# A change to a kernel

A Trainium2 kernel in raw Bass. Each change is traced through the code before it is run; then its result is given, and at the end why.

## The kernel

This version passes the check below. Parts that the changes do not touch are left out, as marked.

~~~python
import concourse.bass as bass
from concourse import mybir
from contextlib import ExitStack
def kernel_body(
    nc: bass.Bass,
    x: bass.AP,
    src: bass.AP,
    dst: bass.AP,
    edge_attr: bass.AP,
    edge_type: bass.AP,
    edge_weight: bass.AP,
    W1n: bass.AP,
# ... lines 13 to 27 left out
):
    f32 = mybir.dt.float32
    bf16 = mybir.dt.bfloat16
    i32 = mybir.dt.int32
    ALU = mybir.AluOpType
    ACT = mybir.ActivationFunctionType
    AX = mybir.AxisListType
    P = 128
    N, F = x.shape
    E, DE = edge_attr.shape
    R, B = w_comp.shape
    H = W1n.shape[1]
    SLOPE, EPS = 0.1, 1e-5
    assert F == 64 and H == P and DE * 4 == P and B == 4 and 2 * F == P
    NB = -(-N // P)
    LAST_ROWS = N - (NB - 1) * P
    PAIRS = NB // 2
    assert NB == 2 * PAIRS and PAIRS % 2 == 1
    J = 4
    ST = P * J
    FULL = E // ST
    TAIL_P = (E - FULL * ST) // J
    assert TAIL_P * J == E - FULL * ST and 0 < TAIL_P < P
    GROUP = 5
    BODY = 2 * GROUP
    BODIES = FULL // BODY
    assert FULL == BODY * BODIES
    TILES = FULL + 1
    AHEAD = 3
    RC = FULL // P
    R_REST = FULL - RC * P
    node_table = nc.dram_tensor("node_table", (NB * P, F), f32, kind="Internal").ap()
    node_table2 = nc.dram_tensor("node_table2", (NB * P, F), f32, kind="Internal").ap()
    def grouped(a):
        return a[0 : FULL * ST].rearrange("(g s p j) -> g p s j", s=GROUP, p=P, j=J)
    def rest(a):
        return a[FULL * ST : E].rearrange("(p j) -> p j", j=J)
    weight_flat = edge_weight.rearrange("e o -> (e o)")
    attr_groups = edge_attr[0 : FULL * ST, :].rearrange("(g s p j) k -> g p s (j k)", s=GROUP, p=P, j=J)
    attr_rest = edge_attr[FULL * ST : E, :].rearrange("(p j) k -> p (j k)", j=J)
    ctx = ExitStack()
    with ctx:
        def sb(name, shape, dt=f32):
            return ctx.enter_context(nc.sbuf_tensor(name, shape, dt))
        def pb(name, shape, dt=f32):
            return ctx.enter_context(nc.psum_tensor(name, shape, dt))
# ... lines 74 to 81 stand in the diff
        work_i = work[:, :].bitcast(i32)
        at_w = 2 * J * B * F
        is_rel = work[:, at_w : at_w + GROUP * J * R].rearrange("p (e r) -> p e r", r=R)
        at_w += GROUP * J * R
        coef_terms = work[:, at_w : at_w + GROUP * J * B * R].rearrange("p (e b r) -> p e b r", b=B, r=R)
        at_w += GROUP * J * B * R
        onehot_x = work[:, at_w : at_w + J * P].rearrange("p (j n) -> p j n", j=J)
        at_w += J * P
        onehot = work[:, at_w : at_w + 2 * J * P].rearrange("p (r j n) -> p r j n", r=2, j=J)
        dst_rows = work_i[:, 0 : RC * ST].rearrange("p (c e) -> p c e", c=RC)
        dst_rows_r = work_i[0:R_REST, RC * ST : (RC + 1) * ST]
        dst_rows_t = work_i[0:1, (RC + 1) * ST : (RC + 1) * ST + TAIL_P * J]
        at_w = (RC + 2) * ST
        b2e_parts = work[0:1, at_w : at_w + 3 * J * F // 2].bitcast(bf16).rearrange(
            "o (t j f) -> o t j f", t=3, j=J)
        rows = sb("rows", [P, BODY, J, F])
# ... lines 98 to 115 stand in the diff
        b1n_c = sb("b1n_c", [H, 1])
        b1n_low = sb("b1n_low", [H, 1])
        b2n_r = sb("b2n_r", [P, F])
        W1e_d = sb("W1e_d", [P, 2, P])
        W2e_d = sb("W2e_d", [P, P])
        b1e_c = sb("b1e_c", [P, 1])
        b1e_low = sb("b1e_low", [P, 1])
# ... lines 123 to 125 left out
        b2e_3 = sb("b2e_3", [3, J * F], bf16)
        ones_3 = sb("ones_3", [3, P], bf16)
# ... lines 128 to 133 left out
        basis = sb("basis", [P, 2, F])
        wcomp_r = sb("wcomp_r", [P, R, B])
        RCH = RC + 2
# ... lines 137 to 156 stand in the diff
        s_pool = sem("s_pool")
        s_zero = sem("s_zero")
        s_b2e = sem("s_b2e")
        s_b2e3 = sem("s_b2e3")
        s_setup = sem("s_setup")
        s_spans = sem("s_spans")
        s_bcast = sem("s_bcast")
        s_control = sem("s_control")
# ... lines 165 to 181 left out
        gathered = [[sem(f"gathered{l}_{u}") for u in range(BODY)] for l in range(2)]
        transposed = sem("transposed")
        attr_copied = sem("attr_copied")
        mm1_done = sem("mm1_done")
        low_ready = sem("low_ready")
        hid_ready = sem("hid_ready")
# ... lines 188 to 199 stand in the diff
        x_scattered = [sem(f"x_scattered{l}") for l in range(2)]
        x_added = [sem(f"x_added{l}") for l in range(2)]
        centered = sem("centered")
        squared = sem("squared")
        var_ready = sem("var_ready")
        std_ready = sem("std_ready")
# ... lines 206 to 210 left out
        def tile_of(i, u):
            return i * BODY + u
        def slot_of(u):
            return u % BODY
        def half_of(u):
            return (u % BODY) // GROUP
        def uses(i, u):
            return i + (u // BODY) + 1
        def const_loads(sp):
# ... lines 220 to 224 left out
            ld(W1n_d[0:F, 0, :], W1n)
            ld(W1n_d[F:P, 1, :], W1n)
            ld(W2n_s[:], W2n)
            ld(b1n_c[:], b1n.rearrange("(p o) -> p o", o=1))
            ld(b2n_r[:], b2n.rearrange("(o f) -> o f", o=1).to_broadcast([P, F]))
            for pr in range(2):
                for h in range(2):
                    at = (2 * pr + h) * DE
                    ld(W1e_d[at : at + DE, pr, h * F : h * F + F], W1e)
            ld(W2e_d[0:F, 0:F], W2e)
            ld(W2e_d[F:P, F:P], W2e)
            b1e_v = b1e.rearrange("(p o) -> p o", o=1)
            ld(b1e_c[0:F, :], b1e_v)
            ld(b1e_c[F:P, :], b1e_v)
            ld(b2e_f[:], b2e.rearrange("(o f) -> o f", o=1))
            ld(gamma_r[:], gamma.rearrange("(o f) -> o f", o=1).to_broadcast([P, F]))
            ld(beta_r[:], beta.rearrange("(o f) -> o f", o=1).to_broadcast([P, F]))
            ld(hbias_r[:], h_bias.rearrange("(o f) -> o f", o=1).to_broadcast([P, F]))
            ld(res_c[:], res_w.rearrange("(o f) -> o f", o=1).to_broadcast([P, 1]))
            ld(dp_c[:], dp_scale.rearrange("(o f) -> o f", o=1).to_broadcast([P, 1]))
            ld(basis[:], rel_basis.rearrange("(q b) i o -> (b i) q o", q=2))
# ... lines 246 to 251 left out
        NODE_STORES = PAIRS // 2 + 1
        MID_STORES = CHUNKS
        ALL_GATHERS = 16 * J
        @block.sync
        def _(sp):
# ... lines 257 to 262 left out
            sp.dma_start(x_sb[:, cut : NB - 1, :], x_main[:, cut:, :]).then_inc(s_rows, 16)
            sp.dma_start(x_sb[0:LAST_ROWS, NB - 1, :], x[(NB - 1) * P : N, :]).then_inc(s_rows, 16)
# ... lines 265 to 274 left out
            sp.dma_start(b2e_3[:], b2e_parts.rearrange("o t j f -> o t (j f)")).then_inc(s_b2e3, 16)
            def load_group(l, h, g):
# ... lines 277 to 282 left out
                if l == 0:
                    sp.dma_start(attr[:, h, :, :], attr_groups[g]).then_inc(attr_loaded[h], 16)
# ... lines 285 to 291 left out
            def load_tail(l):
                sp.dma_start(src_ix[0:TAIL_P, 0, 0:J], rest(src)).then_inc(src_loaded[l][0], 16)
                sp.dma_start(dst_ix[0:TAIL_P, 0, 0:J], rest(dst)).then_inc(dst_loaded[l][0], 16)
                if l == 0:
                    sp.dma_start(attr[0:TAIL_P, 0, 0, :], attr_rest).then_inc(attr_loaded[0], 16)
                else:
                    sp.dma_start(etype[0:TAIL_P, 0, 0:J], rest(edge_type)).then_inc(type_loaded[0], 16)
                    sp.dma_start(enorm[0:TAIL_P, 0, 0:J], rest(weight_flat)).then_inc(norm_loaded[0], 16)
            def layer_loads(l):
                with sp.Fori(0, BODIES - 1) as i:
                    for h in range(2):
                        sp.wait_ge(msg_ready[l], i * BODY + (h + 1) * GROUP)
                        load_group(l, h, i * 2 + (2 + h))
                sp.wait_ge(msg_ready[l], (BODIES - 1) * BODY + GROUP)
# ... lines 306 to 308 left out
            table_v = node_table[0 : (NB - 2) * P, :].rearrange("(i b p) f -> i p b f", b=4, p=P)
            with sp.Fori(0, PAIRS // 2) as i:
                sp.wait_ge(node_out, i * 2 + 2)
                sp.dma_start(table_v[i], xt_all[:, bass.ds(i * 4, 4), :]).then_inc(table_ready, 16)
            sp.wait_ge(node_out, PAIRS)
            sp.dma_start(
                node_table[(NB - 2) * P :, :].rearrange("(b p) f -> p b f", p=P), xt_all[:, NB - 2 :, :]
            ).then_inc(table_ready, 16)
            layer_loads(0)
            sp.wait_ge(msg_ready[0], TILES)
# ... lines 319 to 327 left out
            for c in range(CHUNKS2):
                sp.wait_ge(normed2, c + 1)
                lo, hi = c * CH2, min((c + 1) * CH2, NB - 1)
# ... lines 331 to 333 left out
            sp.dma_start(out[(NB - 1) * P : N, :], x_sb[0:LAST_ROWS, NB - 1, :]).then_inc(s_out, 16)
            sp.wait_ge(s_out, 16 * (CHUNKS2 + 1))
        @block.gpsimd
        def _(pool):
            nc.gpsimd.memset(W1n_d[:], 0.0).then_inc(s_zero, 1)
            nc.gpsimd.memset(W1e_d[:], 0.0).then_inc(s_zero, 1)
# ... lines 340 to 347 stand in the diff
            ).then_inc(s_pool, 1)
            nc.gpsimd.memset(ones_3[:], 1.0).then_inc(s_pool, 1)
            def stage(q, k):
                pool.wait_ge(s_rows, 16 * 5)
                nc.gpsimd.tensor_copy(
                    x_pair[:, k, :], x_sb[:, bass.ds(q * 2, 2), :].rearrange("p b f -> p (b f)")
# ... lines 354 to 363 left out
            nc.gpsimd.memset(acc0[:], 0.0).then_inc(s_pool, 1)
            nc.gpsimd.memset(acc1[:], 0.0).then_inc(s_pool, 1)
            def gather(l, i, u, slot_used=None):
                table = (node_table, node_table2)[l]
                if slot_used is not None:
                    pool.wait_ge(msg_ready[l], slot_used)
                if (u % GROUP) == 0:
                    pool.wait_ge(src_loaded[l][half_of(u)], uses(i, u) * 16)
                pool.sem_inc(gathers_begun, 1)
                for j in range(J):
                    col = (u % GROUP) * J + j
                    nc.gpsimd.indirect_dma_start(
                        rows[:, slot_of(u), j, :], None, table,
                        bass.IndirectOffsetOnAxis(ap=src_ix[:, half_of(u), col : col + 1], axis=0),
                    ).then_inc(gathered[l][slot_of(u)], 16)
            for l in range(2):
                ready, count = ((table_ready, 16 * NODE_STORES), (table2_ready, 16 * MID_STORES))[l]
                pool.wait_ge(ready, count)
                for u in range(BODY):
                    gather(l, 0, u)
                with pool.Fori(1, BODIES) as i:
                    for u in range(BODY):
                        gather(l, i, u, i * BODY + (u + 1 - BODY))
                gather(l, BODIES, 0, FULL + 1 - BODY)
        @block.scalar
        def _(act):
            act.wait_ge(s_const, 16 * CONST_LOADS)
            nc.scalar.mul(b1n_low[:], b1n_c[:], SLOPE).then_inc(s_setup, 1)
            nc.scalar.mul(b1e_low[:], b1e_c[:], SLOPE).then_inc(s_setup, 1)
            act.wait_ge(s_setup, 2)
            def node_copy(q):
                act.wait_ge(node_T, q + 1)
                nc.scalar.copy(attrT[:], ps_T[:]).then_inc(node_copied, 1)
# ... lines 397 to 403 stand in the diff
                for k in range(2):
                    node_copy(i * 2 + (k + 1))
                    node_lower(i * 2 + k, k)
            node_lower(PAIRS - 1, 0)
            def edge_copy(i, u):
                act.wait_ge(transposed, tile_of(i, u) + 1)
                nc.scalar.copy(attrT[:], ps_T[:]).then_inc(attr_copied, 1)
# ... lines 411 to 426 stand in the diff
            for u in range(BODY + 1):
                step(BODIES - 1, u)
            def square(k, count, cols):
                act.wait_ge(centered, count)
                nc.scalar.activation(work[:, cols], acc0[:, :, :].rearrange("p b f -> p (b f)")[:, cols],
# ... lines 432 to 438 stand in the diff
            for c in range(CHUNKS):
                for norm in range(2):
                    n += 1
                    cols, blocks = chunk(c, CH)
                    square(0, n, cols)
                    root(n, blocks)
            for c in range(CHUNKS2):
                n += 1
                cols, blocks = chunk(c, CH2)
                square(0, n, cols)
                root(n, blocks)
        @block.vector
        def _(dve):
            steps = [0]
            def link(ins):
# ... lines 454 to 461 stand in the diff
            link(nc.vector.tensor_tensor(scale_c[:], res_c[:], dp_c[:], ALU.mult))
            rest_of = b2e_f
            for t in range(3):
                part = b2e_parts[:, t, :, :]
                link(nc.vector.tensor_copy(part, rest_of[:].rearrange("o (j f) -> o j f", j=1).to_broadcast([1, J, F])))
                if t < 2:
                    link(nc.vector.tensor_copy(b2e_up[:], b2e_parts[:, t, 0, :]))
                    link(nc.vector.tensor_tensor(b2e_res[:], rest_of[:], b2e_up[:], ALU.subtract))
                    rest_of = b2e_res
            dve.sem_inc(s_b2e, 1)
            dve.wait_ge(s_rows, 16 * 5)
            for v, op in enumerate((ALU.min, ALU.max)):
# ... lines 474 to 493 stand in the diff
                nc.vector.tensor_tensor(
                    xt_all[:, bass.ds(q * 2, 2), :],
                    ps_o[k][:, 0 : 2 * F].rearrange("p (b f) -> p b f", b=2),
                    b2n_r[:].rearrange("p (o f) -> p o f", o=1).to_broadcast([P, 2, F]),
                    ALU.add,
                ).then_inc(node_out, 1)
            dve.wait_ge(s_b2e3, 16)
            node_hidden(0, 0)
            with dve.Fori(0, PAIRS // 2) as i:
                for k in range(2):
# ... lines 504 to 512 stand in the diff
                s = tile_of(i, u)
                nc.vector.tensor_tensor(
                    rel[:, h, :, :],
                    dst_ix[:, h, :].rearrange("p (s j) -> p s j", j=J),
# ... lines 517 to 610 stand in the diff
                return slice(c * n * F, (c + 1) * n * F), slice(c * n, (c + 1) * n)
            def by_block(ap, n):
                return ap.rearrange("p (b f) -> p b f", f=F)
            def over_features(ap, n):
                return ap.rearrange("p (b o) -> p b o", o=1).to_broadcast([P, n, F])
            def over_blocks(ap, n):
                return ap.rearrange("p (o f) -> p o f", o=1).to_broadcast([P, n, F])
            def center(c, n):
                cols, bl = blocks_of(c, n)
                o = by_block(o_all[:, cols], n)
                link(nc.vector.tensor_reduce(mean[:, bl], o, axis=AX.X, op=ALU.add))
                link(nc.vector.tensor_scalar(mean[:, bl], mean[:, bl], 1.0 / F, None, ALU.mult))
                nc.vector.tensor_tensor(o, o, over_features(mean[:, bl], n), ALU.subtract).then_inc(centered, 1)
            def variance(c, n, count):
                cols, bl = blocks_of(c, n)
                dve.wait_ge(squared, count)
                link(nc.vector.tensor_reduce(var[:, bl], by_block(work[:, cols], n), axis=AX.X, op=ALU.add))
                nc.vector.tensor_scalar(var[:, bl], var[:, bl], 1.0 / F, EPS, ALU.mult, ALU.add).then_inc(
                    var_ready, 1
                )
# ... lines 631 to 644 stand in the diff
                n_norm += 1
                variance(c, CH, n_norm)
                link(by_std(o, c, CH, n_norm, o))
                link(nc.vector.tensor_tensor(o, o, over_blocks(gamma_r[:], CH), ALU.mult))
                link(nc.vector.tensor_tensor(o, o, over_blocks(beta_r[:], CH), ALU.add))
                link(nc.vector.tensor_tensor(o_all[:, cols], o_all[:, cols], x_all[:, cols], ALU.add))
# ... lines 651 to 653 left out
                by_std(o, c, CH, n_norm, by_block(x_all[:, cols], CH)).then_inc(normed, 1)
            def coefficients(i, u, rows_p=P, cols=GROUP * J):
                h = half_of(u)
                dve.wait_ge(type_loaded[h], uses(i, u) * 16)
                link_l(nc.vector.tensor_tensor(
                    is_rel,
                    etype[:, h, :].rearrange("p (e o) -> p e o", o=1).to_broadcast([P, GROUP * J, R]),
                    iota_f[:].rearrange("p (o r) -> p o r", o=1).to_broadcast([P, GROUP * J, R]),
                    ALU.is_equal))
                dve.wait_ge(norm_loaded[h], uses(i, u) * 16)
                link_l(nc.vector.tensor_tensor(
                    is_rel, is_rel,
                    enorm[:, h, :].rearrange("p (e o) -> p e o", o=1).to_broadcast([P, GROUP * J, R]),
                    ALU.mult))
                link_l(nc.vector.tensor_tensor(
                    coef_terms,
# ... lines 670 to 677 stand in the diff
                ins.then_inc(s_link, 1)
# ... lines 679 to 685 stand in the diff
                    scaled[:, ring, :, :, :],
                    rows[:, slot_of(u), :, :].rearrange("p j (o f) -> p j o f", o=1).to_broadcast([P, J, B, F]),
                    coef[:, h, at : at + J, :].rearrange("p j (b o) -> p j b o", o=1).to_broadcast([P, J, B, F]),
                    ALU.mult,
                ).then_inc(msg_ready[1], 1)
            def prepare1(i, u, tail=False):
                if tail:
                    relative_tail(1)
                    coefficients(i, u)
# ... lines 695 to 717 stand in the diff
                o = by_block(o_all[:, cols], CH2)
                dve.wait_ge(transformed, c + 1)
                nc.vector.tensor_tensor(
                    o, by_block(ps_o[c % 2][:, 0 : CH2 * F], CH2), over_blocks(hbias_r[:], CH2), ALU.add
                ).then_inc(bias_added, 1)
                dve.wait_ge(bias_added, c + 1)
                link(nc.vector.scalar_tensor_tensor(
                    o_all[:, cols], o_all[:, cols], 0.0, x_all[:, cols], ALU.max, ALU.add))
                center(c, CH2)
                n_norm += 1
                variance(c, CH2, n_norm)
# ... lines 729 to 735 stand in the diff
                    rows_c = (P, R_REST, 1)[max(0, c - RC + 1)]
                    at = FULL if c == RCH - 1 else c * P
                    last = nc.tensor.matmul(
                        ps_agg[v][:, at : at + rows_c],
                        spans[0:rows_c, c, v : v + 1].to_broadcast([rows_c, P]),
                        ident[0:rows_c, 0:rows_c], start=True, stop=True,
                    )
            last.then_inc(s_bcast, 1)
            def node_transpose(q, k):
                pe.wait_ge(node_staged, q + 1)
                nc.tensor.transpose(ps_T[:], x_pair[:, k, :], ident[:]).then_inc(node_T, 1)
            def node_first(q, k):
# ... lines 748 to 754 stand in the diff
                pe.wait_ge(node_hid, q + 1)
                for b in range(2):
                    last = nc.tensor.matmul(
                        ps_o[k][:, b * F : (b + 1) * F], hid[:, k, b * P : (b + 1) * P], W2n_s[:],
                        start=True, stop=True,
                    )
                last.then_inc(node_mm2, 1)
# ... lines 762 to 777 left out
            further, k_reg, x_done = (pe.alloc_register(f"pe_{n}") for n in ("further", "k", "x_done"))
            def attr_transpose(i, u):
                if u % GROUP == 0:
                    pe.wait_ge(attr_loaded[half_of(u)], uses(i, u) * 16)
                nc.tensor.transpose(ps_T[:], attr[:, half_of(u), u % GROUP, :], ident[:]).then_inc(
                    transposed, 1
                )
            def edge_first(i, u):
# ... lines 786 to 802 stand in the diff
            def sum_by_target(l, hot, bank, ring):
# ... lines 804 to 810 stand in the diff
                    for j in range(J):
                        last = nc.tensor.matmul(
                            bank[:, pr * P : (pr + 1) * P],
                            scaled[:, ring, j, 2 * pr : 2 * pr + 2, :].rearrange("p b f -> p (b f)"),
# ... lines 815 to 841 stand in the diff
            pe.wait_ge(node_out, PAIRS)
# ... lines 843 to 861 stand in the diff
                    pe.wait_ge(bias_added, c - 1)
# ... lines 863 to 869 stand in the diff
_INS = ['x', 'src', 'dst', 'edge_attr_32', 'edge_type_8', 'edge_weight1', 'L0_gnn_W1n', 'L0_gnn_b1n', 'L0_gnn_W2n',
        'L0_gnn_b2n', 'L0_gnn_W1e', 'L0_gnn_b1e', 'L0_gnn_W2e', 'L0_gnn_b2e', 'L0_gnn_res_w', 'L0_gnn_dp_scale',
        'L0_gnn_gamma', 'L0_gnn_beta', 'L1_gnn_weight', 'L1_gnn_w_comp', 'L1_gnn_h_bias']
_OUTS = [((12500, 64), 'float32')]
def kernel(**inputs):
# ... lines 875 to 884 left out
    for i, (shape, dtype) in enumerate(_OUTS):
# ... lines 886 to 891 left out
~~~

## The check

Each version is built for the chip and then run in the instruction-level simulator with its race detector on. The run must end, and the outputs must be finite and agree with the reference within bounds. A version can fail by a data race, a semaphore race, a deadlock, NaN or inf, wrong values, a read of memory that it has not written, or a refusal by the build. The simulator fills memory that was never written with NaN and refuses most reads of bytes that still belong to an earlier tile.

## Change 1, to the kernel above

~~~diff
--- before.py
+++ after.py
@@ -74,8 +74,8 @@
         def sem(name):
             return ctx.enter_context(nc.semaphore(name))
         x_sb = sb("x_sb", [P, NB, F])
-        acc0 = sb("acc0", [P, NB, F])
-        acc1 = sb("acc1", [P, NB, 2, P])
+        acc0 = sb("acc0", [P, NB + 1, F])
+        acc1 = sb("acc1", [P, 2, (NB + 1) * P])
         work = sb("work", [P, NB * F])
         xt_all = work[:, :].rearrange("p (b f) -> p b f", f=F)
         scaled = work[:, 0 : 2 * J * B * F].rearrange("p (r j b f) -> p r j b f", r=2, j=J, b=B)
@@ -98,18 +98,20 @@
         attr = sb("attr", [P, 2, GROUP, J * DE])
         src_ix = sb("src_ix", [P, 2, GROUP * J], i32)
         dst_ix = sb("dst_ix", [P, 2, GROUP * J], i32)
-        etype = sb("etype", [P, 2, GROUP * J], i32)
-        enorm = sb("enorm", [P, 2, GROUP * J])
+        GJ = GROUP * J
+        attr_flat = attr[:, :, :, :].rearrange("p h s k -> p (h s k)")
+        etype = attr_flat[:, 0 : 2 * GJ].bitcast(i32).rearrange("p (h e) -> p h e", h=2)
+        enorm = attr_flat[:, 2 * GJ : 4 * GJ].rearrange("p (h e) -> p h e", h=2)
+        coef = attr_flat[:, 4 * GJ : (4 + 2 * B) * GJ].rearrange("p (h e b) -> p h e b", h=2, b=B)
         rel = sb("rel", [P, 2, GROUP, J])
         rel_x = sb("rel_x", [P, J])
-        x_pair = sb("x_pair", [P, 2, 2 * F])
+        x_pair = rows[:, 0, :, :].rearrange("p (k b) f -> p k (b f)", k=2)
         attrT = sb("attrT", [P, P])
         low = sb("low", [P, 2, 2 * P])
         hid = sb("hid", [P, 2, 2 * P])
-        msg = work[:, 0 : J * F].rearrange("p (j f) -> p j f", j=J)
-        coef = sb("coef", [P, 2, GROUP * J, B])
+        msg = work[:, 0 : 2 * J * F].rearrange("p (r j f) -> p r j f", r=2, j=J)
         ident = sb("ident", [P, P])
-        iota_i = sb("iota_i", [P, P], i32)
+        iota_i = work_i[:, NB * F - P : NB * F]
         iota_f = sb("iota_f", [P, R])
         W1n_d = sb("W1n_d", [P, 2, H])
         W2n_s = sb("W2n_s", [H, F])
@@ -137,20 +139,27 @@
         spans_i = sb("spans_i", [P, RCH, 2], i32)
         spans = sb("spans", [P, RCH, 2])
         base = sb("base", [P, TILES])
-        control = sb("control", [1, TILES, 2], i32)
+        control = sb("control", [1, TILES, 3], i32)
+        turn = work[:, 0:TILES]
+        turn_i = work_i[:, TILES : 2 * TILES]
+        block_i = work_i[0:1, 2 * TILES : 3 * TILES]
+        mask_hi = sb("mask_hi", [P, TILES], bf16)
+        mask_lo = sb("mask_lo", [P, TILES], bf16)
+        part_i = sb("part_i", [P, 1], i32)
+        part_f = sb("part_f", [P, 1])
         CH = 14
         CHUNKS = NB // CH
         CH2 = 7
         CHUNKS2 = NB // CH2
-        mean = sb("mean", [P, NB])
-        var = sb("var", [P, NB])
-        std = sb("std", [P, NB])
-        rstd = sb("rstd", [P, NB])
+        mean = low[:, 0, 0:NB]
+        var = low[:, 1, 0:NB]
         ps_T = pb("ps_T", [P, P])
-        ps_z = [pb(f"ps_z{k}", [P, 512]) for k in range(2)]
+        ps_z = pb("ps_z", [P, 512])
         ps_o = [pb(f"ps_o{k}", [P, 512]) for k in range(2)]
         ps_agg = [pb(f"ps_agg{k}", [P, 512]) for k in range(2)]
+        ps_x = pb("ps_x", [P, 512])
         ps_iota = pb("ps_iota", [P, 512])
+        node_z = [ps_z, ps_x]
         s_const = sem("s_const")
         s_x = sem("s_x")
         s_rows = sem("s_rows")
@@ -188,12 +197,10 @@
         mm2_done = sem("mm2_done")
         msg_ready = [sem("msg_ready"), sem("scaled_ready")]
         rel_ready = [sem(f"rel_ready{l}") for l in range(2)]
-        coef_ready = sem("coef_ready")
         rel_moved = [sem(f"rel_moved{l}") for l in range(2)]
         s_link = sem("s_link")
         gathers_begun = sem("gathers_begun")
         all_added = sem("all_added")
-        onehot_ready = [sem(f"onehot_ready{l}") for l in range(2)]
         scattered = [sem(f"scattered{l}") for l in range(2)]
         added = [sem(f"added{l}") for l in range(2)]
         x_onehot_ready = [sem(f"x_onehot_ready{l}") for l in range(2)]
@@ -340,8 +347,9 @@
             nc.gpsimd.memset(W2e_d[:], 0.0).then_inc(s_zero, 1)
             nc.gpsimd.memset(x_sb[:, NB - 1, :], 0.0).then_inc(s_zero, 1)
             nc.gpsimd.memset(ident[:], 0.0).then_inc(s_pool, 1)
-            nc.gpsimd.iota(iota_i[:], pattern=[[1, P]], base=0, channel_multiplier=0).then_inc(s_pool, 1)
-            pool.wait_ge(s_pool, 2)
+            nc.gpsimd.iota(iota_i, pattern=[[1, P]], base=0, channel_multiplier=0).then_inc(s_pool, 1)
+            nc.gpsimd.iota(part_i[:], pattern=[[0, 1]], base=0, channel_multiplier=1).then_inc(s_pool, 1)
+            pool.wait_ge(s_pool, 3)
             nc.gpsimd.affine_select(
                 out=ident[:], in_=ident[:], compare_op=ALU.not_equal, fill=1.0, base=0,
                 pattern=[[-1, P]], channel_multiplier=1,
@@ -397,7 +405,7 @@
             def node_lower(q, k):
                 act.wait_ge(node_mm1, q + 1)
                 nc.scalar.activation(
-                    low[:, k, :], ps_z[k][:, 0 : 2 * P], ACT.Identity, bias=b1n_low[:], scale=SLOPE
+                    low[:, k, :], node_z[k][:, 0 : 2 * P], ACT.Identity, bias=b1n_low[:], scale=SLOPE
                 ).then_inc(node_low, 1)
             node_copy(0)
             with act.Fori(0, PAIRS // 2) as i:
@@ -411,16 +419,18 @@
             def edge_lower(i, u):
                 act.wait_ge(mm1_done, tile_of(i, u) + 1)
                 nc.scalar.activation(
-                    low[:, 0, :], ps_z[0][:, 0 : 2 * P], ACT.Identity, bias=b1e_low[:], scale=SLOPE
+                    low[:, 0, :], ps_z[:, 0 : 2 * P], ACT.Identity, bias=b1e_low[:], scale=SLOPE
                 ).then_inc(low_ready, 1)
             def step(i, u, last=TILES):
-                if last is None or i * BODY + u + 1 < TILES:
-                    edge_lower(i, u + 1)
                 if last is None or i * BODY + u + 2 < TILES:
-                    edge_copy(i, u + 2)
+                    edge_lower(i, u + 2)
+                if last is None or i * BODY + u + 3 < TILES:
+                    edge_copy(i, u + 3)
             edge_copy(0, 0)
             edge_lower(0, 0)
             edge_copy(0, 1)
+            edge_lower(0, 1)
+            edge_copy(0, 2)
             with act.Fori(0, BODIES - 1) as i:
                 for u in range(BODY):
                     step(i, u, None)
@@ -432,7 +442,7 @@
                                      ACT.Square).then_inc(squared, 1)
             def root(count, blocks):
                 act.wait_ge(var_ready, count)
-                nc.scalar.activation(std[:, blocks], var[:, blocks], ACT.Sqrt).then_inc(std_ready, 1)
+                nc.scalar.activation(var[:, blocks], var[:, blocks], ACT.Sqrt).then_inc(std_ready, 1)
             def chunk(c, n):
                 return slice(c * n * F, (c + 1) * n * F), slice(c * n, (c + 1) * n)
             n = 0
@@ -454,8 +464,10 @@
                 steps[0] += 1
                 ins.then_inc(s_dve, 1)
                 dve.wait_ge(s_dve, steps[0])
-            dve.wait_ge(s_pool, 2)
-            nc.vector.tensor_copy(ps_iota[:, 0:P], iota_i[:])
+            dve.wait_ge(s_pool, 3)
+            for k in range(2):
+                nc.vector.tensor_copy(ps_iota[:, k * P : (k + 1) * P], iota_i)
+            nc.vector.tensor_copy(part_f[:], part_i[:])
             nc.vector.tensor_copy(iota_f[:], iota_i[:, 0:R])
             link(nc.vector.memset(spans_i[:], 0))
             dve.wait_ge(s_const, 16 * CONST_LOADS)
@@ -474,20 +486,26 @@
                 nc.vector.tensor_reduce(spans_i[:, 0:RC, v], dst_rows, axis=AX.X, op=op)
                 nc.vector.tensor_reduce(spans_i[0:R_REST, RC, v : v + 1], dst_rows_r, axis=AX.X, op=op)
                 link(nc.vector.tensor_reduce(spans_i[0:1, RC + 1, v : v + 1], dst_rows_t, axis=AX.X, op=op))
-            link(nc.vector.tensor_scalar(spans_i[:], spans_i[:], 7, None, ALU.logical_shift_right))
             link(nc.vector.tensor_copy(spans[:], spans_i[:]))
-            nc.vector.tensor_tensor(
-                spans[:, :, 1], spans[:, :, 1], spans[:, :, 0], ALU.subtract
-            ).then_inc(s_spans, 1)
+            link(nc.vector.tensor_tensor(spans_i[:, :, 1], spans[:, :, 1], spans[:, :, 0], ALU.subtract))
+            link(nc.vector.tensor_scalar(spans_i[:, :, 1], spans_i[:, :, 1], 7, None, ALU.logical_shift_right))
+            nc.vector.tensor_copy(spans[:, :, 1], spans_i[:, :, 1]).then_inc(s_spans, 1)
             dve.wait_ge(s_bcast, 1)
-            nc.vector.tensor_scalar(base[:], ps_agg[0][:, 0:TILES], float(P), None, ALU.mult)
-            nc.vector.tensor_copy(control[:, :, 0], ps_agg[0][0:1, 0:TILES])
-            nc.vector.tensor_copy(control[:, :, 1], ps_agg[1][0:1, 0:TILES]).then_inc(s_control, 1)
-            dve.wait_ge(s_control, 1)
+            nc.vector.tensor_copy(base[:], ps_agg[0][:, 0:TILES])
+            nc.vector.tensor_copy(control[:, :, 0], ps_agg[1][0:1, 0:TILES])
+            link(nc.vector.tensor_copy(turn_i, ps_agg[0][:, 0:TILES]))
+            link(nc.vector.tensor_scalar(block_i, turn_i[0:1, :], 7, None, ALU.logical_shift_right))
+            link(nc.vector.tensor_scalar(turn_i, turn_i, P - 1, None, ALU.bitwise_and))
+            link(nc.vector.tensor_copy(turn, turn_i))
+            nc.vector.tensor_copy(control[:, :, 2], block_i)
+            link(nc.vector.tensor_scalar(control[:, :, 1], turn[0:1, :], -1.0, float(P), ALU.mult, ALU.add))
+            dve.sem_inc(s_control, 1)
+            nc.vector.tensor_scalar(mask_hi[:], turn, part_f[:], None, ALU.is_le)
+            link(nc.vector.tensor_scalar(mask_lo[:], turn, part_f[:], None, ALU.is_gt))
             def node_hidden(q, k):
                 dve.wait_ge(node_low, q + 1)
                 nc.vector.scalar_tensor_tensor(
-                    hid[:, k, :], ps_z[k][:, 0 : 2 * P], b1n_c[:], low[:, k, :], ALU.add, ALU.max
+                    hid[:, k, :], node_z[k][:, 0 : 2 * P], b1n_c[:], low[:, k, :], ALU.add, ALU.max
                 ).then_inc(node_hid, 1)
             def node_store(q, k):
                 dve.wait_ge(node_mm2, q + 1)
@@ -504,9 +522,18 @@
                     node_hidden(i * 2 + (k + 1), 1 - k)
                     node_store(i * 2 + k, k)
             node_store(PAIRS - 1, 0)
-            first, further, k_reg, x_done = (
-                dve.alloc_register(f"dve_{n}") for n in ("first", "further", "k", "x_done")
+            window, further, rotation, first_block = (
+                [dve.alloc_register(f"dve_{name}{n}") for n in range(2)]
+                for name in ("window", "further", "rotation", "first_block")
             )
+            k_reg, x_done = (dve.alloc_register(f"dve_{n}") for n in ("k", "x_done"))
+            def span_of(l, i, u):
+                ring = u % 2
+                regs, cols = (
+                    ([further[ring], rotation[ring], first_block[ring]], slice(0, 3)),
+                    ([further[ring], window[ring]], slice(0, 2)),
+                )[l]
+                dve.reg_load(regs, control[0:1, bass.ds(tile_of(i, u), 1), cols].rearrange("p o v -> p (o v)"))
             def relative(l, i, u):
                 h = half_of(u)
                 dve.wait_ge(dst_loaded[l][h], uses(i, u) * 16)
@@ -517,94 +544,101 @@
                     base[:, bass.ds(s, GROUP)].rearrange("p (s o) -> p s o", o=1).to_broadcast([P, GROUP, J]),
                     ALU.subtract,
                 ).then_inc(rel_ready[l], 1)
+                dve.wait_ge(rel_ready[l], i * 2 + (u // GROUP) + 1)
             def relative_tail(l):
                 dve.wait_ge(dst_loaded[l][0], (BODIES + 1) * 16)
-                link(nc.vector.memset(rel[:, 0, 0, :], -1.0))
+                nc.vector.memset(rel[:, 0, 0, :], -1.0).then_inc(rel_ready[l], 1)
+                dve.wait_ge(rel_ready[l], BODIES * 2 + 1)
                 nc.vector.tensor_tensor(
                     rel[0:TAIL_P, 0, 0, :],
                     dst_ix[0:TAIL_P, 0, 0:J],
                     base[0:TAIL_P, FULL : FULL + 1].to_broadcast([TAIL_P, J]),
                     ALU.subtract,
                 ).then_inc(rel_ready[l], 1)
-            def one_hot(o, r, done, wait, count):
-                dve.wait_ge(wait, count)
-                nc.vector.tensor_tensor(
+                dve.wait_ge(rel_ready[l], BODIES * 2 + 2)
+            def one_hot(l, o, r, ring):
+                at = bass.ds(dve.snap(rotation[ring]), P) if l == 0 else slice(0, P)
+                return nc.vector.tensor_tensor(
                     o,
-                    ps_iota[:, 0:P].rearrange("p (o n) -> p o n", o=1).to_broadcast([P, J, P]),
+                    ps_iota[:, at].rearrange("p (o n) -> p o n", o=1).to_broadcast([P, J, P]),
                     r.rearrange("p (j o) -> p j o", o=1).to_broadcast([P, J, P]),
                     ALU.is_equal,
-                ).then_inc(done, 1)
-            def main_one_hot(l, i, u, ring):
-                group_no = i * 2 + (u // GROUP) + 1
-                one_hot(onehot[:, ring, :, :], rel[:, half_of(u), u % GROUP, :], onehot_ready[l],
-                        rel_ready[l], group_no)
-            def sums_at(l, blk):
-                if l == 0:
-                    return acc0[:, bass.ds(blk, 1), :].rearrange("p o f -> p (o f)")
-                return acc1[:, bass.ds(blk, 1), :, :].rearrange("p o q n -> p (o q n)")
-            width = (F, 2 * P)
+                )
+            def add_window(l, s, ring, k, bank):
+                if l == 1:
+                    w = dve.snap(window[ring])
+                    a = acc1[:, :, bass.ds(w + k * P, P)]
+                    return nc.vector.tensor_tensor(
+                        a, a, bank[:, 0 : 2 * P].rearrange("p (q n) -> p q n", q=2), ALU.add)
+                first = dve.snap(first_block[ring])
+                for b, mask in enumerate((mask_hi, mask_lo)):
+                    a = acc0[:, bass.ds(first + k + b, 1), :].rearrange("p o f -> p (o f)")
+                    last = nc.vector.scalar_tensor_tensor(
+                        a, bank[:, 0:F], mask[:, bass.ds(s, 1)], a, ALU.mult, ALU.add)
+                return last
             def add_sums(l, i, u, bank):
-                s = tile_of(i, u)
-                dve.wait_ge(added[l], s)
-                dve.wait_ge(scattered[l], s + 1)
-                a = sums_at(l, dve.snap(first))
-                nc.vector.tensor_tensor(a, a, bank[:, 0 : width[l]], ALU.add).then_inc(added[l], 1)
-            def extras(l, i, u, bank):
+                dve.wait_ge(scattered[l], tile_of(i, u) + 1)
+                add_window(l, tile_of(i, u), u % 2, 0, bank).then_inc(added[l], 1)
+            def extras(l, i, u):
                 s = tile_of(i, u)
                 dve.reg_mov(k_reg, 0)
-                with dve.While(lambda: dve.snap(k_reg) < dve.snap(further)):
-                    with_prev = rel[:, half_of(u), u % GROUP, :]
-                    dve.wait_ge(added[l], s + 1)
-                    nc.vector.tensor_scalar(with_prev, with_prev, float(P), None, ALU.subtract).then_inc(
-                        rel_moved[l], 1
-                    )
+                with dve.While(lambda: dve.snap(k_reg) < dve.snap(further[u % 2])):
+                    r = rel[:, half_of(u), u % GROUP, :]
+                    dve.wait_ge(added[l], s + 2)
                     dve.reg_add(x_done, x_done, 1)
-                    one_hot(onehot_x, with_prev, x_onehot_ready[l], rel_moved[l], dve.snap(x_done))
+                    nc.vector.tensor_scalar(r, r, float(P), None, ALU.subtract).then_inc(rel_moved[l], 1)
+                    dve.wait_ge(rel_moved[l], dve.snap(x_done))
+                    one_hot(l, onehot_x, r, u % 2).then_inc(x_onehot_ready[l], 1)
                     dve.wait_ge(x_scattered[l], dve.snap(x_done))
-                    a = sums_at(l, dve.snap(first) + dve.snap(k_reg) + 1)
-                    nc.vector.tensor_tensor(a, a, bank[:, 0 : width[l]], ALU.add).then_inc(x_added[l], 1)
+                    add_window(l, s, u % 2, dve.snap(k_reg) + 1, ps_x).then_inc(x_added[l], 1)
                     dve.wait_ge(x_added[l], dve.snap(x_done))
                     dve.reg_add(k_reg, k_reg, 1)
-            def spans_of(i, u):
-                dve.reg_load(
-                    [first, further],
-                    control[0:1, bass.ds(tile_of(i, u), 1), :].rearrange("p o v -> p (o v)"),
-                )
+            def main_one_hot(l, i, u):
+                if u > 0 or not (isinstance(i, int) and i == 0):
+                    dve.wait_ge(added[l], tile_of(i, u))
+                one_hot(l, onehot[:, u % 2, :, :], rel[:, half_of(u), u % GROUP, :], u % 2)
             def edge_hidden(i, u):
                 dve.wait_ge(low_ready, tile_of(i, u) + 1)
                 nc.vector.scalar_tensor_tensor(
-                    hid[:, 0, :], ps_z[0][:, 0 : 2 * P], b1e_c[:], low[:, 0, :], ALU.add, ALU.max
+                    hid[:, 0, :], ps_z[:, 0 : 2 * P], b1e_c[:], low[:, 0, :], ALU.add, ALU.max
                 ).then_inc(hid_ready, 1)
             def message(i, u):
                 dve.wait_ge(gathered[0][slot_of(u)], uses(i, u) * ALL_GATHERS)
                 dve.wait_ge(mm2_done, tile_of(i, u) + 1)
                 nc.vector.tensor_tensor(
-                    msg.rearrange("p j f -> p (j f)"),
-                    ps_o[0][:, 0 : J * F],
+                    msg[:, u % 2, :, :].rearrange("p j f -> p (j f)"),
+                    ps_o[u % 2][:, 0 : J * F],
                     rows[:, slot_of(u), :, :].rearrange("p j f -> p (j f)"),
                     ALU.mult,
                 ).then_inc(msg_ready[0], 1)
-            def step0(i, u, tail=False):
-                spans_of(i, u)
-                if tail and i * BODY + u == FULL:
+            def prepare0(i, u, tail=False):
+                span_of(0, i, u)
+                if tail:
                     relative_tail(0)
                 elif u % GROUP == 0:
                     relative(0, i, u)
-                main_one_hot(0, i, u, 0)
+                main_one_hot(0, i, u)
                 message(i, u)
-                if not (tail and i * BODY + u + 1 >= TILES):
-                    edge_hidden(i, u + 1)
-                add_sums(0, i, u, ps_agg[0])
-                extras(0, i, u, ps_agg[1])
-            dve.wait_ge(s_pool, 6)
+            def step0(i, u, last=None):
+                if last is None or u + 1 <= last:
+                    prepare0(i, u + 1, tail=(last is not None and u + 1 == last))
+                if last is None or u + 2 <= last:
+                    edge_hidden(i, u + 2)
+                add_sums(0, i, u, ps_agg[u % 2])
+                extras(0, i, u)
+            dve.wait_ge(s_pool, 7)
             dve.wait_ge(table_ready, 16 * NODE_STORES)
+            for l in range(2):
+                dve.sem_inc(added[l], 1)
             dve.reg_mov(x_done, 0)
             edge_hidden(0, 0)
+            edge_hidden(0, 1)
+            prepare0(0, 0)
             with dve.Fori(0, BODIES - 1) as i:
                 for u in range(BODY):
                     step0(i, u)
             for u in range(BODY + 1):
-                step0(BODIES - 1, u, tail=True)
+                step0(BODIES - 1, u, last=BODY)
             o_all = acc0[:, :, :].rearrange("p b f -> p (b f)")
             x_all = x_sb[:, :, :].rearrange("p b f -> p (b f)")
             def blocks_of(c, n):
@@ -631,14 +665,14 @@
             def by_std(o, c, n, count, target):
                 cols, bl = blocks_of(c, n)
                 dve.wait_ge(std_ready, count)
-                link(nc.vector.reciprocal(rstd[:, bl], std[:, bl]))
-                return nc.vector.tensor_tensor(target, o, over_features(rstd[:, bl], n), ALU.mult)
+                link(nc.vector.reciprocal(var[:, bl], var[:, bl]))
+                return nc.vector.tensor_tensor(target, o, over_features(var[:, bl], n), ALU.mult)
             n_norm = 0
             for c in range(CHUNKS):
                 cols, bl = blocks_of(c, CH)
                 o = by_block(o_all[:, cols], CH)
                 if c == 0:
-                    dve.wait_ge(added[0], TILES)
+                    dve.wait_ge(added[0], TILES + 1)
                 link(nc.vector.scalar_tensor_tensor(
                     o_all[:, cols], o_all[:, cols], scale_c[:], x_all[:, cols], ALU.mult, ALU.add))
                 center(c, CH)
@@ -670,8 +704,7 @@
                     is_rel.rearrange("p e (o r) -> p e o r", o=1).to_broadcast([P, GROUP * J, B, R]),
                     wcomp_r[:].rearrange("p r b -> p b r").rearrange("p (o b) r -> p o b r", o=1).to_broadcast([P, GROUP * J, B, R]),
                     ALU.mult))
-                nc.vector.tensor_reduce(coef[:, h, :, :], coef_terms, axis=AX.X, op=ALU.add).then_inc(
-                    coef_ready, 1)
+                link_l(nc.vector.tensor_reduce(coef[:, h, :, :], coef_terms, axis=AX.X, op=ALU.add))
             l_steps = dve.alloc_register("dve_link")
             dve.reg_mov(l_steps, 0)
             def link_l(ins):
@@ -679,7 +712,6 @@
                 dve.reg_add(l_steps, l_steps, 1)
                 dve.wait_ge(s_link, dve.snap(l_steps))
             def scale_rows(i, u, ring):
-                dve.wait_ge(coef_ready, i * 2 + (u // GROUP) + 1)
                 dve.wait_ge(gathered[1][slot_of(u)], uses(i, u) * ALL_GATHERS)
                 h, at = half_of(u), (u % GROUP) * J
                 nc.vector.tensor_tensor(
@@ -695,23 +727,25 @@
                 elif u % GROUP == 0:
                     relative(1, i, u)
                     coefficients(i, u)
-                main_one_hot(1, i, u, u % 2)
+                main_one_hot(1, i, u)
                 scale_rows(i, u, u % 2)
             def finish1(i, u):
-                spans_of(i, u)
                 add_sums(1, i, u, ps_agg[u % 2])
-                extras(1, i, u, ps_z[0])
+                extras(1, i, u)
+            link(nc.vector.tensor_copy(control[:, :, 1], base[0:1, :]))
             dve.reg_mov(x_done, 0)
             prepare1(0, 0)
             with dve.Fori(0, BODIES - 1) as i:
                 for u in range(BODY):
+                    span_of(1, i, u)
                     prepare1(i, u + 1)
                     finish1(i, u)
             for u in range(BODY + 1):
+                span_of(1, BODIES - 1, u)
                 if u < BODY:
                     prepare1(BODIES - 1, u + 1, tail=(u + 1 == BODY))
                 finish1(BODIES - 1, u)
-            dve.wait_ge(added[1], TILES)
+            dve.wait_ge(added[1], TILES + 1)
             nc.vector.memset(spans_i[0:1, 0, :], 0).then_inc(all_added, 1)
             for c in range(CHUNKS2):
                 cols, bl = blocks_of(c, CH2)
@@ -729,7 +763,7 @@
                 by_std(o, c, CH2, n_norm, by_block(x_all[:, cols], CH2)).then_inc(normed2, 1)
         @block.tensor
         def _(pe):
-            pe.wait_ge(s_pool, 4)
+            pe.wait_ge(s_pool, 5)
             pe.wait_ge(s_spans, 1)
             for v in range(2):
                 for c in range(RCH):
@@ -748,7 +782,7 @@
                 pe.wait_ge(node_copied, q + 1)
                 for b in range(2):
                     last = nc.tensor.matmul(
-                        ps_z[k][:, b * P : (b + 1) * P], W1n_d[:, b, :], attrT[:], start=True, stop=True
+                        node_z[k][:, b * P : (b + 1) * P], W1n_d[:, b, :], attrT[:], start=True, stop=True
                     )
                 last.then_inc(node_mm1, 1)
             def node_second(q, k):
@@ -786,17 +820,17 @@
                 pe.wait_ge(attr_copied, tile_of(i, u) + 1)
                 for pr in range(2):
                     last = nc.tensor.matmul(
-                        ps_z[0][:, pr * P : (pr + 1) * P], W1e_d[:, pr, :], attrT[:], start=True, stop=True
+                        ps_z[:, pr * P : (pr + 1) * P], W1e_d[:, pr, :], attrT[:], start=True, stop=True
                     )
                 last.then_inc(mm1_done, 1)
             def edge_second(i, u):
                 pe.wait_ge(hid_ready, tile_of(i, u) + 1)
                 nc.tensor.matmul(
-                    ps_o[0][:, 0 : J * F], ones_3[:], b2e_3[:], start=True, stop=False, skip_group_check=True
+                    ps_o[u % 2][:, 0 : J * F], ones_3[:], b2e_3[:], start=True, stop=False, skip_group_check=True
                 )
                 for pr in range(2):
                     last = nc.tensor.matmul(
-                        ps_o[0][:, pr * P : (pr + 1) * P], hid[:, 0, pr * P : (pr + 1) * P], W2e_d[:],
+                        ps_o[u % 2][:, pr * P : (pr + 1) * P], hid[:, 0, pr * P : (pr + 1) * P], W2e_d[:],
                         start=False, stop=(pr == 1), skip_group_check=True,
                     )
                 last.then_inc(mm2_done, 1)
@@ -804,7 +838,7 @@
                 if l == 0:
                     for j in range(J):
                         last = nc.tensor.matmul(
-                            bank[:, 0:F], hot[:, j, :], msg[:, j, :], start=(j == 0), stop=(j == J - 1)
+                            bank[:, 0:F], hot[:, j, :], msg[:, ring, j, :], start=(j == 0), stop=(j == J - 1)
                         )
                     return last
                 for pr in range(2):
@@ -815,27 +849,25 @@
                             hot[:, j, :], start=(j == 0), stop=(j == J - 1),
                         )
                 return last
-            def scatter(l, i, u, ring, bank, bank_x):
-                s = tile_of(i, u)
-                pe.reg_load(further, control[0:1, bass.ds(s, 1), 1:2].rearrange("p o v -> p (o v)"))
-                pe.wait_ge(onehot_ready[l], s + 1)
+            def scatter(l, i, u):
+                s, ring = tile_of(i, u), u % 2
+                pe.reg_load(further, control[0:1, bass.ds(s, 1), 0:1].rearrange("p o v -> p (o v)"))
                 pe.wait_ge(msg_ready[l], s + 1)
-                sum_by_target(l, onehot[:, ring, :, :], bank, ring).then_inc(scattered[l], 1)
+                sum_by_target(l, onehot[:, ring, :, :], ps_agg[ring], ring).then_inc(scattered[l], 1)
                 pe.reg_mov(k_reg, 0)
                 with pe.While(lambda: pe.snap(k_reg) < pe.snap(further)):
                     pe.reg_add(k_reg, k_reg, 1)
                     pe.reg_add(x_done, x_done, 1)
                     pe.wait_ge(x_onehot_ready[l], pe.snap(x_done))
-                    sum_by_target(l, onehot_x, bank_x, ring).then_inc(x_scattered[l], 1)
-            def step0(i, u, tail=False):
-                scatter(0, i, u, 0, ps_agg[0], ps_agg[1])
-                at = i * BODY + u if tail else 0
-                if at + 1 < TILES:
-                    edge_second(i, u + 1)
-                if at + 2 < TILES:
-                    edge_first(i, u + 2)
-                if at + 3 < TILES:
-                    attr_transpose(i, u + 3)
+                    sum_by_target(l, onehot_x, ps_x, ring).then_inc(x_scattered[l], 1)
+            def step0(i, u, last=None):
+                scatter(0, i, u)
+                if last is None or u + 2 <= last:
+                    edge_second(i, u + 2)
+                if last is None or u + 3 <= last:
+                    edge_first(i, u + 3)
+                if last is None or u + 4 <= last:
+                    attr_transpose(i, u + 4)
             pe.reg_mov(x_done, 0)
             pe.wait_ge(s_control, 1)
             pe.wait_ge(s_b2e3, 16)
@@ -843,19 +875,20 @@
             attr_transpose(0, 0)
             edge_first(0, 0)
             attr_transpose(0, 1)
-            edge_second(0, 0)
-            edge_first(0, 1)
-            attr_transpose(0, 2)
+            for u in range(2):
+                edge_second(0, u)
+                edge_first(0, u + 1)
+                attr_transpose(0, u + 2)
             with pe.Fori(0, BODIES - 1) as i:
                 for u in range(BODY):
                     step0(i, u)
             for u in range(BODY + 1):
-                step0(BODIES - 1, u, tail=True)
+                step0(BODIES - 1, u, last=BODY)
             pe.reg_mov(x_done, 0)
             with pe.Fori(0, BODIES) as i:
                 for u in range(BODY):
-                    scatter(1, i, u, u % 2, ps_agg[u % 2], ps_z[0])
-            scatter(1, BODIES, 0, 0, ps_agg[0], ps_z[0])
+                    scatter(1, i, u)
+            scatter(1, BODIES, 0)
             pe.wait_ge(all_added, 1)
             for c in range(CHUNKS2):
                 if c >= 2:
@@ -863,7 +896,7 @@
                 for b in range(CH2):
                     for pr in range(2):
                         last = nc.tensor.matmul(
-                            ps_o[c % 2][:, b * F : (b + 1) * F], acc1[:, c * CH2 + b, pr, :], basis[:, pr, :],
+                            ps_o[c % 2][:, b * F : (b + 1) * F], acc1[:, pr, (c * CH2 + b) * P : (c * CH2 + b + 1) * P], basis[:, pr, :],
                             start=(pr == 0), stop=(pr == 1),
                         )
                 last.then_inc(transformed, 1)
~~~

### Trace

1. Hunks in order.
- acc0 becomes `[P, NB + 1, F]`; acc1 becomes `[P, 2, (NB + 1) * P]`.
- etype, enorm and coef move into `attr`; x_pair into `rows` slot 0; iota_i into the end of `work`; msg gains a ring of 2.
- control gets 3 columns; turn, turn_i and block_i lie in `work`; mask_hi, mask_lo (bf16), part_i and part_f are new; mean and var move into `low`; std and rstd go.
- PSUM: `ps_z` is single, `ps_x` is new.
- coef_ready and onehot_ready are removed.
- Pool: one more iota, so s_pool counts shift by one.
- ACT and PE run the edge MLP one tile further ahead; ps_o and ps_agg alternate by `u % 2`.
- DVE: spans use the raw minimum as base; rotation, masks, prepare/step split, `added` starts at 1.
- Final transform indexes the new acc1 layout.

2. Banks and s_pool. PSUM holds ps_T, ps_z, ps_o×2, ps_agg×2, ps_x, ps_iota: eight tensors, as before. s_pool: ident 1, iota 2, part_i 3, affine_select 4, ones_3 5, acc0 and acc1 7. The waits 3, 3, 5 and 7 match.

3. Space. E is not printed. N = 12500 gives NB = 98; E = 200000 (FULL 390, TAIL_P 80, RC 3) fits every assert and is used as an example. Removed: 160 + 160 + 1024 + 640 + 512 + 4·392 = 4064 bytes. Added: 256 + 1024 + 1564 + 2·782 + 8 = 4416. Net +352. Total: x_sb 25088, acc0 25344, acc1 101376, work 25088, rows 10240, attr 5120 make 192256; the small printed tensors through wcomp_r, with plausible sizes for the omitted ones, reach about 203820; spans, base, control (4692), masks and part reach about 211730. The Trainium skill's SBUF page gives about 208 KiB usable, 212992. It fits narrowly, with rounding of small tensors still inside; the omitted lines keep this from being exact.

4. Do the `work` aliases collide? work has 6272 words. turn, turn_i and block_i end at 3·391 = 1173; b2e_parts starts at (3+2)·512 = 2560, so the sync DMA reading it is untouched. iota_i is 6144..6271, past b2e_parts' end at 2944. dst_rows lies under turn, but its last reductions are linked before turn_i is written. `xt_all` overwrites all of this only in node_store, after the linked masks and after `dve.wait_ge(s_b2e3, 16)`.

5. Is the rotation right? `control[:, :, 1]` is 128 − turn, in 1..128, and ps_iota holds two copies of 0..127, so the slice ends at most at 256. Position p holds (p − turn) mod 128; a target with offset rel lands at p = (rel + turn) mod 128. For p ≥ turn it belongs to block `first`, mask_hi (`turn is_le part`); for p < turn to first + 1, mask_lo. Example: base 300 gives turn 44, block 2; target 390 has rel 90, p = 6, block 3 row 6 = 390. Correct.

6. Bounds. further = (max − min) >> 7, so base + 128·further ≤ max ≤ 12499. acc0's block reaches at most 97 + 1 = 98, inside 99. acc1's window ends at most at 12627, inside 12672. The shift now works on int differences copied from exact fp32 values; each dependent step is linked.

7. Registers. prepare0 loads `[further, rotation, first_block]` from columns 0:3; control stores further, rotation, block in that order. Step t prepares t+1 into the other ring before add t uses its own. BODY is even, so parity follows across bodies, and tile 390 is ring 0. Layer 1 rewrites column 1 with base, linked, before span_of(1). PE reads only column 0 in layer 1, different bytes of the same rows.

8. Adds to overlapping windows are read-modify-writes; is there a wait between them? `added` starts at 1, so after tiles 0..k it is k+2. In step t−1, main_one_hot(t) waits `added ≥ t`, which means add t−2 is done, before add t−1 issues. t = 1: ≥ 1 met by sem_inc. t = 50: ≥ 50 needs add 48. t = 390: add 388. No self-wait appears. extras waits s+2, its own add, and each extra waits x_added. The two masked adds hit different blocks. Ends wait TILES + 1.

9. PE reuse of ps_agg[t%2]: scatter t waits msg_ready ≥ t+1; message t was issued after `added ≥ t`, so add t−2 has read the bank. onehot and msg ring t%2 are rewritten after add t−2 waited for scattered. With onehot_ready gone, PE relies on message's increment; one_hot is an earlier VectorE instruction, and the skill's PSUM page calls that queue strict FIFO. ps_x: the next x one-hot comes after x_added.

10. Lookahead on PE/ACT. Prologue PE: T0 F0 T1 S0 F1 T2 S1 F2 T3; then step t: scatter t, S(t+2), F(t+3), T(t+4). ACT: copy 0, lower 0, copy 1, lower 1, copy 2, then lower t+2, copy t+3. DVE: H0 H1 prepare 0, then prepare t+1, H(t+2), add t. S(t+2) needs H(t+2), which needs F(t+2), issued in step t−1: no cycle. prepare t+1 needs S(t+1), also from step t−1. extras t on DVE waits only for scatter t. F(t+3) overwrites ps_z after S(t+2) waited hid_ready. hid, low, attrT and ps_T chain through mm1_done and attr_copied. S(t+2) overwrites ps_o[t%2] after scatter t saw message t. Ends: `u + 2 <= last`, +3 and +4 all stop at tile 390.

11. Group loads. sync reloads half h after message 4, 9, ...; tile 10's relative needs that load, and by then message 4 is past. rel_ready: 78 group increments, then 79 and 80 in the tail, matching `BODIES * 2 + 1` and `+ 2`. relative(u=10) writes half 0 while extras of tile 9 uses half 1.

12. Other aliases. x_pair is read by PE before table_ready, and slot 0 is gathered after it. etype, enorm and coef take 240 of attr's 1280 words; sync waits `msg_ready[0], TILES` before layer 1, by which time every transpose is done; the exact load lines are left out. coef is linked by link_l. mean and var in `low` follow the last edge_hidden; the in-place square root sits between var_ready and std_ready.

13. Operands. A bf16 `[P, 1]` mask serves as the scalar of scalar_tensor_tensor; the skill's VectorE page allows a scalar at its own dtype. Each instruction has one PSUM tensor input. The register offset of that scalar is a form no printed line of the old code shows; the skill does not forbid it, nor does it confirm it.

14. Weighing. No fault was followed to a failure. The riskiest new access is the unsynchronised-looking reuse of ps_agg and acc0 across overlapping tiles, closed by `dve.wait_ge(added[l], tile_of(i, u))` ahead of message. Remaining doubts are the narrow space and the register-addressed bf16 scalar, both build refusals. The forecast is a pass.

Verdict before the run: it passes the check (chance of passing: 77 in 100).

### Result

The version failed with a data race.

~~~text
RaceCondition: Single-core race (core 0)
READ(acc0) without proper synchronization with prior op WRITE(acc0) which is DVE instruction #2164, but this READ is only synchronized with DVE instructions through #2162.
Prior Instruction I-4106 : DVE TensorScalarPtr out=[dt.float32@acc0_set:R[DVE_tmp_4104][[6336, 128], [1, 64]]] in=[dt.float32@ps_agg1_set:[[512, 128], [1, 64]], dt.bfloat16@mask_lo_set+389:[[391, 128], [1, 1]], dt.float32@acc0_set:R[DVE_tmp_4104][[6336, 128], [1, 64]]] op0=AluOpType.mult reverse0=False op1=AluOpType.add reverse1=False apply_transpose=False is_tensor_scalar_addr=False is_scalar_tensor_tensor=True is_tensor_tensor_scan=False negate_second_output=False  update:S[added0]++1
Current Instruction I-4200 : DVE TensorScalarPtr out=[dt.float32@acc0_set:R[DVE_tmp_4198][[6336, 128], [1, 64]]] in=[dt.float32@ps_agg0_set:[[512, 128], [1, 64]], dt.bfloat16@mask_hi_set+390:[[391, 128], [1, 1]], dt.float32@acc0_set:R[DVE_tmp_4198][[6336, 128], [1, 64]]] op0=AluOpType.mult reverse0=False op1=AluOpType.add reverse1=False apply_transpose=False is_tensor_scalar_addr=False is_scalar_tensor_tensor=True is_tensor_tensor_scan=False negate_second_output=False 
  Fi
~~~

## Trying a fix

The message pairs I-4106, the `mask_lo` add of tile 389 (DVE #2164), with I-4200, the `mask_hi` add of tile 390. Its last line is cut. In `step0`, `prepare0` for tile t+1 waits `added` >= t+1, and since `added` starts at 1 this proves add t-1 before add t. At tile 390 `u + 1 <= last` is false, so no prepare runs. The newest wait on `added` is >= 390, add 388; `scattered` proves only message 390, issued before both adds of 389, which fits #2162. The change dropped `dve.wait_ge(added[l], s)` from `add_sums`. A repair must prove add t-1, count t+1, before every add. Layer 1's last `finish1` also lacks a prepare, so `add_sums` is the place that mends both layers.

~~~diff
--- before.py
+++ after.py
@@ -578,4 +578,5 @@
                 return last
             def add_sums(l, i, u, bank):
+                dve.wait_ge(added[l], tile_of(i, u) + 1)
                 dve.wait_ge(scattered[l], tile_of(i, u) + 1)
                 add_window(l, tile_of(i, u), u % 2, 0, bank).then_inc(added[l], 1)
~~~

Before add t the semaphore holds 1 plus t earlier adds, so the new wait is satisfiable: 1 at tile 0, 391 at tile 390. It covers the tail of both layers and repeats a proven fact elsewhere, so no deadlock or new semaphore race should arise. No space or count changes. The build and the run up to layer 0's last tile went through; the remaining risk is a second fault in the norms or in layer 1, where `low`, `attr` and `acc1` are reused. Chance of passing: 84 in 100.

The patched version passed the check.

The run confirms that the added wait clears the layer 0 race and lets the check finish; the patched version was not run on a chip. The patch cures the fault. At all other tiles the wait repeats what the next tile's preparation has established, so it adds no ordering there. Layer 1's last add had the same gap, but no run tested it alone. A wait in `step0` and in layer 1's last loop, where no tile is prepared, would serve too. "The newest wait on `added` is >= 390" holds only when `extras` of tile 389 makes no trip; a trip waits `s + 2`, 391.

## Why change 1 failed

A read-modify-write of acc0 or acc1 needs a wait or an explicit drain that covers the previous window's add, because two windows may overlap. Before the change, `dve.wait_ge(added[l], s)` stood in `add_sums` itself and so guarded each add, the last included.

The Trainium skill's VectorE page says that DRAIN does not make a same-engine read-after-write safe, so queue order alone does not guarantee on a chip that add 390 reads what add 389 wrote. Whether this pair, with sequencer instructions between, would read stale data is not run.

The trace in hindsight. Step 8 went wrong. It states the rule correctly, "add t−2 is done, before add t−1 issues", and then takes as its last trip "t = 390: add 388". That line is the wait in step 389; it guards add 389. The step assumed that the last preparation guards the last add.

`if last is None or u + 1 <= last` in `step0`, `if u < BODY` in layer 1, and the removed wait showed the gap before the run. The step's "extras waits s+2" is true of each trip, but it stands inside a `While` that may run no trip, so it does not guard add 390. "Ends wait TILES + 1" comes after add 390 and orders nothing between the two adds.

Step 14 repeats the error by naming the wait in `main_one_hot` as what closes the acc0 reuse. The printed part of the space total, the rotation and the ring counts recount correctly, and the printed width 391 agrees with the example. Its two build doubts did not occur: the failing version was built and ran to tile 390, and the patched version passed.

To carry over. When a wait on earlier accumulations moves from the add into the preparation of the next tile, find the wait that guards the last add, where no next tile is prepared, and do not count waits inside a loop that may run no trip.
